# A change to a kernel

A Trainium2 kernel in raw Bass. Each change is traced through the code before it is run; then its result is given, and at the end why.

## The inputs

The reference program's inputs, by name, type and shape:

~~~text
L0_attn_inp: float32 [4, 2048, 512]
L0_attn_W_in: float32 [512, 2048]
L0_attn_conv_w: float32 [4, 1, 1024]
L0_attn_conv_b: float32 [1024]
L0_attn_W_x: float32 [1024, 32]
L0_attn_W_dt: float32 [1024, 1024]
L0_attn_b_dt: float32 [1024]
L0_attn_W_out: float32 [1024, 512]
L0_attn_A: float32 [1024, 16]
L0_attn_D: float32 [1024]
L0_ffn_W_r: float32 [512, 512]
L0_ffn_W_k: float32 [512, 512]
L0_ffn_W_v: float32 [512, 512]
L0_ffn_mu_r: float32 [512]
L0_ffn_mu_k: float32 [512]
~~~

## The kernel

This version passes the check below. Parts that the changes do not touch are left out, as marked.

~~~python
from contextlib import ExitStack
import concourse.bass as bass
from concourse import mybir
F32 = mybir.dt.float32
F32R = mybir.dt.float32r
ALU = mybir.AluOpType
ACT = mybir.ActivationFunctionType
P = 128
BATCH, SEQ, DM = 4, 2048, 512
DI, DS, KC = 1024, 16, 4
EPS = 1e-5
NB = DM // P
ND = DI // P
PAD_L, PAD_R = 1, 2
FT = 512
FJ = FT // P
# ... lines 17 to 23 left out
MC = SEQ // T
SG = 2
SD = 1
NG = DS // SG
NU = NG * ND
# ... lines 29 to 37 left out
def ffn_phase(nc, name, x_in, w_r, w_k, w_v, mu_r, mu_k, out, ahead, hT_pad=None):
# ... lines 39 to 41 left out
    with ExitStack() as ctx:
# ... lines 43 to 50 left out
        half = sb("half", [P, FJ])
# ... lines 52 to 143 left out
        def _(sp):
# ... lines 145 to 165 left out
            def body(b, c, i, left):
                if mixer and left == 2:
                    sp.wait_ge(s_xr, BATCH * FC)
                    sp.wait_ge(s_out, 16 * i)
                    for half in range(2):
                        columns = slice(half * DI, (half + 1) * DI)
# ... lines 172 to 194 left out
        def _(pool):
            nc.gpsimd.memset(ident[:, :], 0.0).then_inc(s_id, 1)
            nc.gpsimd.memset(half[:, :], -0.5).then_inc(s_id, 1)
# ... lines 198 to 203 left out
            def power(which, k):
                pool.wait_ge(s_ve, k + 1)
                nc.gpsimd.tensor_tensor(rstd[:, which], ve[:, which], half[:, :], ALU.pow).then_inc(s_rs, 1)
# ... lines 207 to 331 left out
        def _(dve):
# ... lines 333 to 358 left out
            def mixed(i, slot, n, lo, hi, done, low):
# ... lines 360 to 365 left out
                elif not (isinstance(i, int) and i == 0):
# ... lines 367 to 381 left out
            def centre(half):
                for c in range(2 * half, 2 * half + 2):
# ... lines 384 to 454 left out
        def _(pe):
            M = nc.tensor
            def turn_weights(nth, of=range(NB)):
                for g, n, c in groups(nth, of):
# ... lines 459 to 462 left out
                    elif nth == 1:
# ... lines 464 to 475 left out
            def turn1(i):
                def bank(f):
                    if f >= 2:
                        pe.wait_ge(s_tc, NB * i + f - 1)
                    elif isinstance(i, int) and i < 2:
                        pe.wait_ge(s_wc, (2 * i + 1) * NB - 1 + f)
                    elif mixer and not (isinstance(i, int) and i < 3):
# ... lines 483 to 486 left out
            def turn2(i, blocks=range(NB)):
                def bank(f):
                    if f >= 2:
                        pe.wait_ge(s_t2c, NB * i + f - 1)
                    elif isinstance(i, int) and i >= BATCH * FC - 2:
# ... lines 492 to 545 left out
            def w_in_means(half):
                for c in range(2 * half, 2 * half + 2):
                    if half:
# ... lines 549 to 576 left out
def mixer_phase(nc, hT_pad, xs_in, ahead, w_dt, w_out, w_k, mu_r, mu_k, bc_dram, w_in_dram, out):
# ... lines 578 to 581 left out
    LAST = BATCH * MC - 1
    with ExitStack() as ctx:
# ... lines 584 to 588 left out
        w_in_sb, w_x_sb = ahead.w_in, ahead.w_x
        cs = ahead.w_in.rearrange("p f (h s t) -> p (f h) s t", s=SG, t=T)
        w_u = sb("w_u", [P, NB, P])
        w_z = sb("w_z", [P, NB, P])
        w_d = sb("w_d", [P, ND, P])
        w_o = sb("w_o", [P, NW, DM])
        cw, cb, bdt, d_sb, a_sb = ahead.cw, ahead.cb, ahead.bdt, ahead.d, ahead.a
        hst = sb("hst", [P, ND, DS])
        hT = [ahead.hT0, sb("hT1", [P, NB, TH])]
        u = sb("u", [P, 2, ND, T])
        en = sb("en", [P, T])
        dl = sb("dl", [P, NL, T])
        du = sb("du", [P, 2, T])
        gy = sb("gy", [P, 2, ND, T])
        bs = sb("bs", [P, NG, SG, T])
        dbu = sb("dbu", [P, NM, SG, T])
        hc = sb("hc", [P, NC, SD, T])
        hx = sb("hx", [P, NX2, SD, T])
        hp = sb("hp", [P, NH, SG - SD, T])
        xo = sb("xo", [P, 2, DM])
        yt = sb("yt", [P, T])
        bc = yt[0:2 * DS, :]
        xl = hT[(LAST - 1) % 2]
        w_last = u[:, (LAST - 1) % 2]
        ps_y = [ctx.enter_context(nc.psum_tensor(f"mx_ps_y{n}", [P, 512], F32)) for n in range(2)]
        ps_c = ctx.enter_context(nc.psum_tensor("mx_ps_c", [P, 512], F32))
        ps_da = [ctx.enter_context(nc.psum_tensor(f"mx_ps_da{n}", [P, SD, T], F32)) for n in range(NA)]
        ps_m = [ctx.enter_context(nc.psum_tensor(f"mx_ps_m{n}", [P, 512], F32)) for n in range(NP)]
        s_id = sem("ident_made")
        s_wv = ahead.s_wv
        s_ws = sem("w_in_stored")
        s_wu = sem("w_in_slice_loaded")
        s_wz = sem("w_gate_slice_loaded")
        s_wd = sem("w_dt_slice_loaded")
        s_wo = [sem(f"w_out_slice_loaded{n}") for n in range(NW)]
        s_wl = sem("last_w_out_loaded")
        s_ht = [ahead.s_h0, sem("hT_loaded1")]
        s_pi = sem("input_in_psum")
        s_pz = sem("gate_in_psum")
        s_pb = sem("bc_in_psum")
        s_pd = sem("dt_in_psum")
        s_pq = sem("out_part_summed")
        s_po = sem("last_out_summed")
        s_c0 = sem("conv_tap0")
        s_cv = sem("conv_steps")
        s_cq = sem("conv_ready")
        s_u = sem("u_ready")
        s_bc = sem("bc_copied")
        s_bcd = sem("bc_stored")
        s_bl = [sem(f"b_loaded{n}") for n in range(NG // 2)]
        s_cl = [sem(f"c_loaded{n}") for n in range(NG // 2)]
        s_abs = sem("dt_abs")
        s_rl = sem("dt_relu")
        s_en = sem("dt_exp")
        s_sp = sem("dt_log")
        s_dl = sem("delta_ready")
        s_du = sem("du_ready")
        s_m1 = sem("dbu_ready")
        s_da = sem("da_ready")
        s_sc = sem("scanned")
        s_kd = sem("psum_state_kept")
        s_st = sem("sbuf_state_kept")
        s_m2 = sem("psum_states_times_c")
        s_m2x = sem("second_psum_states_times_c")
        s_rcx = sem("second_psum_states_summed")
        s_kdx = sem("second_psum_state_kept")
        s_pr = sem("sbuf_states_times_c")
        s_rc = sem("psum_states_summed")
        s_r = sem("sbuf_states_summed")
        s_zc = sem("z_copied")
        s_zs = sem("z_silu")
        s_yt = sem("y_token_major_copied")
        s_yd = sem("skip_in_psum")
        s_yb = sem("y_turned_back")
        s_g = sem("gated")
        s_x = sem("xs_loaded")
        s_xl = sem("last_xs_loaded")
        s_bz = sem("bc_cleared")
        s_ri = sem("residual_in_psum")
        s_o = sem("out_ready")
# ... lines 669 to 714 stand in the diff
            return sum(m < n for m in ALL_IN_PSUM)
        def step_to(n):
            k = 1
            while n - k in ALL_IN_PSUM:
                k += 1
            return k
        def last_in_sbuf(n):
            while n % NU in ALL_IN_PSUM:
                n -= 1
            return n
        def is0(i):
            return isinstance(i, int) and i == 0
        def due(units, n, i, lag=0):
            shifts = [s for s in (2, 1, 0, -1) if not isinstance(i, int) or 0 <= i + s <= LAST]
            return [(b, s) for s in shifts for b, at in enumerate(units) if at + lag == n - NU * s]
        def due_before(units, n, lag=0):
            return [(b, c) for c in (1, 0) for b, at in enumerate(units) if at + lag + NU * c == n]
        def due_after(units, n, lag=0):
            return [b for b, at in enumerate(units) if at + lag == NU + n]
        def y_sum(b):
            return ps_y[b % 2]
        def last_bank(j):
            return (ps_m[0], ps_m[1], ps_c, ps_y[0])[j]
        def in_bank(c, q):
            return ps_m[q % 2 if is0(c) else 0]
        def over_chunks(eng, prologue, body, epilogue=None):
            if prologue:
                prologue()
            for c in range(MC):
                body(c, c % 2, c == 0)
            with eng.Fori(1, BATCH - 1) as b:
                for c in range(MC):
                    body(MC * b + c, c % 2, c == 0)
            for c in range(MC):
                body(MC * (BATCH - 1) + c, c % 2, c == 0)
            if epilogue:
                epilogue()
        @block.sync
        def _(sp):
            def load_hT(b, c, par):
                sp.dma_start(hT[par][:, :, :], hT_pad[:, :, bass.ds(ROW * b + T * c, TH)]).then_inc(s_ht[par], 16)
            def spread(g, dst, done, first):
                rows = bc_dram[first + SG * g:first + SG * (g + 1), :].rearrange("s t -> (s t)")
                sp.dma_start(dst[:, g].rearrange("p s t -> p (s t)"),
                             rows.unsqueeze(0).to_broadcast([P, SG * T])).then_inc(done[g // 2], 16)
            def store_bc(i):
                sp.wait_ge(s_bc, 16 * (i + 1))
                sp.dma_start(bc_dram[:, :], bc[:, :]).then_inc(s_bcd, 16)
            def load_tile(i, j):
                sp.dma_start(xo[:, j % 2, :], xs_v[i][:, j, :]).then_inc(s_x, 16)
            def store_tile(i, j):
                sp.wait_ge(s_o, TJ * i + (j + 1))
                sp.dma_start(out_v[i][:, j, :], xo[:, j % 2, :]).then_inc(s_out, 16)
                if j < 2:
                    sp.wait_ge(s_out, 16 * (TJ * i + (j + 1)))
                    load_tile(i, j + 2)
                elif not (isinstance(i, int) and i == LAST - 1):
                    sp.wait_ge(s_out, 16 * (TJ * i + (j + 1)))
                    load_tile(i + 1, j - 2)
            def chunk(i, par, b_next, c_next):
                if not is0(i):
                    for j in range(TJ - 1):
                        store_tile(i - 1, j)
                sp.wait_ge(s_pz, ND * (i + 1))
                if not (isinstance(i, int) and i + 2 > LAST):
                    load_hT(b_next, c_next, par)
                else:
                    sp.dma_start(xl[:, :, 0:DM], xs_v[LAST]).then_inc(s_xl, 16)
                if not is0(i):
                    store_tile(i - 1, TJ - 1)
                store_bc(i + 1)
                sp.wait_ge(s_bcd, 16 * (i + 2))
                for g in range(NG):
                    sp.wait_ge(s_m1, NU * i + NU - NG + g + 1)
                    spread(g, bs, s_bl, 0)
                for g in range(NG):
                    sp.wait_ge(s_m2, NU * i + NU - NG + g + 1)
                    sp.wait_ge(s_pr, NU * i + NU - NG + g + 1)
                    spread(g, cs, s_cl, DS)
            load_hT(0, 1, 1)
# ... lines 795 to 803 left out
            sp.wait_ge(s_pi, NI)
            sp.wait_ge(s_ws, 16 * NB)
            for g in range(NG):
# ... lines 807 to 820 left out
            store_tile(LAST - 1, 0)
            sp.wait_ge(s_yb, ND * LAST)
            sp.wait_ge(s_du, ND * LAST)
            sp.dma_start(w_last[:, :, :], w_out_v).then_inc(s_wl, 16)
            for j in range(1, TJ):
                store_tile(LAST - 1, j)
# ... lines 827 to 829 left out
            sp.wait_ge(s_m2, NU * LAST + NU - NG + 4)
            sp.wait_ge(s_pr, NU * LAST + NU - NG + 4)
            sp.dma_start(ahead.tokens(0), out.rearrange("b (c j p) d -> (b c) p j d", c=FC, p=P)[0]).then_inc(ahead.s_x0, 16)
            sp.dma_start(ahead.tokens(1), w_k.rearrange("(o p) c -> p o c", p=P)).then_inc(ahead.s_wk, 16)
            for j in range(TJ):
                sp.wait_ge(s_o, TJ * LAST + (j + 1))
                sp.dma_start(out_v[LAST][:, j, :], xl[:, j, 0:DM]).then_inc(s_out, 16)
        @block.gpsimd
        def _(pool):
# ... lines 839 to 847 left out
            def times_b(i, n, k):
                b, g = divmod(n, NG)
# ... lines 850 to 853 left out
                if not (is0(i) and n < NM):
# ... lines 855 to 861 left out
            def times_c_sbuf(c, n):
                b, g = divmod(n, NG)
# ... lines 864 to 873 left out
            def prologue():
                for n in range(EARLIEST, 0):
                    for b, c in due_before(ADD_AT, n):
                        add_log(c, b)
                    for b, c in due_before(DU_AT, n):
                        delta_u(c, c, b)
            def body(i, par, first):
                for n in range(NU):
                    if is0(i) and n < 2:
                        times_b(i, n, 1)
                    elif n % 2 == 0:
                        times_b(i, n, 2)
                    for bb, s in due(DU_AT, n, i):
                        delta_u(i + s, (par + s) % 2, bb)
                    for m, s in due(TIMES_AT, n, i):
                        times_c(i + s, TIMES[m])
                    for bb, s in due(ADD_AT, n, i):
                        add_log(i + s, bb)
            def epilogue():
                for n in range(NU):
                    for m in due_after(TIMES_AT, n):
                        times_c(LAST, TIMES[m])
            over_chunks(pool, prologue, body, epilogue)
        @block.scalar
        def _(act):
            A = nc.scalar
            def load_w_u(c, b):
                if b == 0 and isinstance(c, int) and c == 1:
                    act.wait_ge(s_ws, 16 * NB)
                act.wait_ge(s_pi, NI * c + 2 * b)
                A.dma_start(w_u[:, :, :], w_in_dram[b]).then_inc(s_wu, 16)
            def load_w_z(c, b):
                if is0(c) and b == 0:
# ... lines 907 to 910 left out
            def load_w_d(c, b):
                if not (is0(c) and b == 0):
                    act.wait_ge(s_pd, ND * c + b)
                A.dma_start(w_d[:, :, :], w_dt_v[:, :, b * P:(b + 1) * P]).then_inc(s_wd, 16)
            def load_w_o(c, m):
                if isinstance(c, int) and c == LAST:
                    return
                if not (is0(c) and m < NW):
                    act.wait_ge(s_pq, TJ * ND * c + (m - NW + 1))
                A.dma_start(w_o[:, m % NW, :], w_out_v[:, m % ND, :]).then_inc(s_wo[m % NW], 16)
            def first_tap(c, cp, q):
                b, h = divmod(q, 2)
                act.wait_ge(s_pi, NI * c + (q + 1))
                if not (isinstance(c, int) and c < 2):
                    act.wait_ge(s_du, ND * (c - 2) + (b + 1))
                A.activation(u[:, cp, b, h * TI:(h + 1) * TI], in_bank(c, q)[:, 0:TI], ACT.Identity, bias=cb[:, b:b + 1],
                             scale=cw[:, 0, b:b + 1]).then_inc(s_c0, 1)
            def silu_u(c, cp, k):
                q = u[:, cp, SB * k:SB * (k + 1), :]
                act.wait_ge(s_cq, NI * c + 2 * SB * (k + 1))
                A.activation(q, q, ACT.Silu).then_inc(s_u, SB)
            def copy_y(c, b):
                act.wait_ge(s_r, NU * c + NG * (b + 1))
                if not (is0(c) and b == 0):
                    act.wait_ge(s_yb, ND * c + b)
                if b == 6 and not (isinstance(c, int) and c == LAST):
# ... lines 937 to 967 left out
            def copy_bc(c):
                act.wait_ge(s_pb, c + 1)
                if not is0(c):
                    act.wait_ge(s_yb, ND * (c - 1) + 6)
                    act.wait_ge(s_bcd, 16 * c)
                A.activation(bc[:, :], ps_c[0:2 * DS, :], ACT.Copy).then_inc(s_bc, 16)
            def relu(c, b):
                act.wait_ge(s_pd, ND * c + (b + 1))
                if not (is0(c) and b == 0):
                    act.wait_ge(s_dl, ND * c + b)
                A.activation(en[:, :], ps_m[1][:, :], ACT.Abs, bias=bdt[:, b:b + 1]).then_inc(s_abs, 1)
                A.activation(dl[:, b % NL, :], ps_m[1][:, :], ACT.Relu, bias=bdt[:, b:b + 1]).then_inc(s_rl, 1)
            def exp_neg(c, b):
                act.wait_ge(s_abs, ND * c + (b + 1))
                A.activation(en[:, :], en[:, :], ACT.Exp, scale=-1.0).then_inc(s_en, 1)
            def log(c, b):
                act.wait_ge(s_en, ND * c + (b + 1))
                A.activation(en[:, :], en[:, :], ACT.Ln, bias=1.0).then_inc(s_sp, 1)
            def keep(c, n):
                if in_psum(2 * n + 1):
                    return
                b, g = divmod(n, NG)
                act.wait_ge(s_sc, 2 * (NU * c + n + 1))
                A.activation(hst[:, b, SG * g + SD:SG * (g + 1)], hp[:, n % NH, :, T - 1], ACT.Copy).then_inc(s_st, step_to(n))
            def before(p):
                return max(q for q in range(p - 2 * NU, p) if DA_BANK[q % (2 * NU)] == DA_BANK[p])
            def bank_scanned(i, p):
                if not is0(i) or before(p) >= 0:
                    act.wait_ge(s_sc, 2 * NU * i + (before(p) + 1))
            def keep_psum(i, p):
                m = before(p)
                if is0(i) and m < 0:
                    return
                n = m // 2
                b, g = divmod(n % NU, NG)
                if m % 2 == 0:
                    act.wait_ge(s_m2, NU * i + (n + 1))
                    A.activation(hst[:, b, SG * g:SG * g + SD], ps_da[DA_BANK[p]][:, :, T - 1], ACT.Copy).then_inc(s_kd, 1)
                    act.wait_ge(s_kd, NU * i + (n + 1))
                else:
                    act.wait_ge(s_m2x, NE * i + extra(n) + 1)
                    A.activation(hst[:, b, SG * g + SD:SG * (g + 1)], ps_da[DA_BANK[p]][:, :, T - 1], ACT.Copy).then_inc(s_kdx, 1)
                    act.wait_ge(s_kdx, NE * i + extra(n) + 1)
            def decay(i, p):
                if in_psum(before(p)):
                    keep_psum(i, p)
                else:
                    bank_scanned(i, p)
                n, half = divmod(p, 2)
                b, g = divmod(n, NG)
                for k in range(SD):
                    s = SG * g + SD * half + k
                    ins = A.activation(ps_da[DA_BANK[p]][:, k, :], dl[:, b % NL, :], ACT.Exp, scale=a_sb[:, b, s:s + 1])
                ins.then_inc(s_da, 1)
            def prologue():
                load_w_d(0, 0)
                act.wait_ge(s_wv, 16 * 6)
                A.preload_act_table_set("silu_and_others")
                for n in range(EARLIEST, 0):
                    for b, c in due_before(IN_AT, n, TAPS):
                        first_tap(c, c, b)
                    if n == RELU_AT[0]:
                        A.preload_act_table_set("natural_log_exp_and_others")
                    for b, c in due_before(RELU_AT, n):
                        relu(c, b)
                        exp_neg(c, b)
                    for b, c in due_before(LOG_AT, n):
                        log(c, b)
                    for b, c in due_before(GATE_AT, n, ZCOPY):
                        copy_z(c, c, b)
                    for b, c in due_before(CLEAR_AT, n):
                        clear_bc(c)
                    for b, c in due_before(BC_COPY_AT, n):
                        copy_bc(c)
                    for b, c in due_before(WU_AT, n):
                        if c == 1:
                            load_w_u(c, b)
                    for b, c in due_before(WZ_AT, n):
                        load_w_z(c, b)
                    for b, c in due_before(WD_AT, n):
                        if b > 0:
# ... lines 1049 to 1077 stand in the diff
                        clear_bc(i + s)
                    for bb, s in due(BC_COPY_AT, n, i):
                        copy_bc(i + s)
                    for j, s in due(EVAC_AT, n, i):
                        copy_out(i + s, j)
                    for j, s in due(RES_AT, n, i):
                        if not (isinstance(i, int) and i + s == LAST):
                            residual(i + s, j)
                    for bb, s in due(RELU_AT, n, i):
                        exp_neg(i + s, bb)
                    for bb, s in due(LOG_AT, n, i):
                        log(i + s, bb)
                    for bb, s in due(WU_AT, n, i):
                        load_w_u(i + s, bb)
                    for bb, s in due(WZ_AT, n, i):
                        load_w_z(i + s, bb)
                    for bb, s in due(WD_AT, n, i):
# ... lines 1095 to 1111 stand in the diff
            over_chunks(act, prologue, body, epilogue)
        @block.vector
        def _(dve):
            V = nc.vector
            def conv(c, cp, q, step):
                b, h = divmod(q, 2)
                x = u[:, cp, b, h * TI:(h + 1) * TI]
                if step == 1:
                    dve.wait_ge(s_c0, NI * c + (q + 1))
                else:
                    dve.wait_ge(s_cv, (KC - 2) * NI * c + ((KC - 2) * q + step - 1))
                V.scalar_tensor_tensor(out=x, in0=in_bank(c, q)[:, step:step + TI], scalar=cw[:, step, b:b + 1],
                                       in1=x, op0=ALU.mult, op1=ALU.add).then_inc(s_cq if step == KC - 1 else s_cv, 1)
            def gated(c, cp, b):
                q = gy[:, cp, b, :]
                dve.wait_ge(s_zs, ND * c + (b + 1))
                dve.wait_ge(s_yb, ND * c + (b + 1))
                V.tensor_tensor(q, y_sum(b)[:, :], q, ALU.mult).then_inc(s_g, 1)
            def last_residual(j):
                dve.wait_ge(s_po, j + 1)
                dve.wait_ge(s_xl, 16)
                V.tensor_tensor(xl[:, j, 0:DM], last_bank(j)[:, :], xl[:, j, 0:DM], ALU.add).then_inc(s_o, 1)
            def scan(i, n, half, first):
                b, g = divmod(n, NG)
                p = 2 * n + half
                s = half
                dve.wait_ge(s_da, 2 * NU * i + (p + 1))
                da = ps_da[DA_BANK[p]][:, 0, :]
                V.tensor_tensor_scan(da if in_psum(p) else hp[:, n % NH, 0, :], da, dbu[:, n % NM, s, :],
                                     0.0 if first else hst[:, b, SG * g + s:SG * g + s + 1],
                                     ALU.mult, ALU.add).then_inc(s_sc, 1)
            def times_c(i, n):
                b, g = divmod(n, NG)
                dve.wait_ge(s_sc, 2 * NU * i + (2 * n + 1))
                if b == 0:
                    dve.wait_ge(s_cl[g // 2], 32 * (i + 1))
                if not (is0(i) and n < NC):
                    dve.wait_ge(s_rc, NU * i + (n - NC + 1))
                V.tensor_tensor(hc[:, n % NC, :, :], ps_da[DA_BANK[2 * n]][:, :, :], cs[:, g, 0:SD, :],
                                ALU.mult).then_inc(s_m2, 1)
            def times_c_second(i, n):
                g, e = n % NG, extra(n)
                dve.wait_ge(s_sc, 2 * NU * i + (2 * n + 2))
                if not (is0(i) and e < NX2):
                    dve.wait_ge(s_rcx, NE * i + (e - NX2 + 1))
                V.tensor_tensor(hx[:, e % NX2, :, :], ps_da[DA_BANK[2 * n + 1]][:, :, :], cs[:, g, SD:SG, :],
                                ALU.mult).then_inc(s_m2x, 1)
            def prologue():
                dve.wait_ge(s_wv, 16 * 6)
                for n in range(EARLIEST, 0):
                    for q, c in due_before(IN_AT, n, TAPS):
                        for step in range(1, KC):
                            conv(c, c, q, step)
            def finish(i, par, n):
                for b, s in due(YG_AT, n, i):
                    gated(i + s, (par + s) % 2, b)
            def taps(i, par, n, step):
                for q, s in due(IN_AT, n, i, TAPS):
                    conv(i + s, (par + s) % 2, q, step)
            def body(i, par, first):
                for n in range(NU):
                    if not first:
                        dve.wait_ge(s_st, NU * i + last_in_sbuf(n - NU) + 1)
                        if n == 0:
                            dve.wait_ge(s_kd, NU * i - 2)
                        if n == NU - 2:
                            dve.wait_ge(s_kd, NU * i)
                        if n in ALL_IN_PSUM[:1]:
                            dve.wait_ge(s_kdx, NE * i)
                    dve.wait_ge(s_m1, NU * i + (n + 1))
                    if not (is0(i) and n < NH):
                        dve.wait_ge(s_r, NU * i + last_in_sbuf(n - NH) + 1)
                    scan(i, n, 0, first)
# ... lines 1185 to 1195 stand in the diff
            def epilogue():
                for n in range(NU):
                    for b in due_after(YG_AT, n):
                        gated(LAST, LAST % 2, b)
                for j in range(TJ):
                    last_residual(j)
            over_chunks(dve, prologue, body, epilogue)
        @block.tensor
        def _(pe):
            M = nc.tensor
            def input_product(c, cp, q):
                b, h = divmod(q, 2)
                if is0(c):
                    if q >= 2:
                        pe.wait_ge(s_cq, q - 1)
                else:
                    pe.wait_ge(s_cq, NI * c + q)
                    if h == 0:
                        pe.wait_ge(s_wu, 16 * (ND * (c - 1) + b + 1))
                if q == 0:
                    pe.wait_ge(s_ht[cp], 8 * (c - cp) + 16)
                for f in range(NB):
                    w = w_in_sb[:, f, b * P:(b + 1) * P] if is0(c) else w_u[:, f, :]
                    ins = M.matmul(in_bank(c, q)[:, 0:TIH], w, hT[cp][:, f, h * TI:h * TI + TIH],
                                   start=(f == 0), stop=(f == NB - 1))
                ins.then_inc(s_pi, 1)
            def gate_product(c, cp, b):
                if is0(c) and b == 0:
                    pe.wait_ge(s_cq, NI)
                else:
                    pe.wait_ge(s_rl, ND * c + b)
                pe.wait_ge(s_wz, 16 * (ND * c + b + 1))
                for f in range(NB):
                    ins = M.matmul(ps_m[1][:, :], w_z[:, f, :], hT[cp][:, f, PAD_L:PAD_L + T],
                                   start=(f == 0), stop=(f == NB - 1))
                ins.then_inc(s_pz, 1)
            def bc_product(c, cp, part):
                ks = BC_K[part]
                if part == 0:
                    pe.wait_ge(s_bz, c + 1)
                pe.wait_ge(s_u, ND * c + (ks[-1] + 1))
                for k in ks:
                    ins = M.matmul(ps_c[0:2 * DS, :], w_x_sb[:, k, :], u[:, cp, k, :],
                                   start=False, stop=(k == ND - 1), skip_group_check=True)
                if ks[-1] == ND - 1:
                    ins.then_inc(s_pb, 1)
            def dt_product(c, cp, b, part):
                ks = DT_K[part]
                if part == 0:
                    pe.wait_ge(s_zc, ND * c + (b + 1))
                    pe.wait_ge(s_wd, 16 * (ND * c + b + 1))
                pe.wait_ge(s_u, ND * c + (ks[-1] + 1))
                for k in ks:
                    ins = M.matmul(ps_m[1][:, :], w_d[:, k, :], u[:, cp, k, :],
                                   start=(k == 0), stop=(k == ND - 1), skip_group_check=True)
                if ks[-1] == ND - 1:
                    ins.then_inc(s_pd, 1)
            def out_product(c, cp, m):
                j, b = divmod(m, ND)
                if b == 0:
                    pe.wait_ge(s_ri, TJ * c + (j + 1))
                if j == 0:
                    pe.wait_ge(s_g, ND * c + (b + 1))
                pe.wait_ge(s_wo[m % NW], 16 * (TJ * ND // NW * c + m // NW + 1))
                M.matmul(ps_c[:, :], gy[:, cp, b, j * P:(j + 1) * P], w_o[:, m % NW, :],
                         start=False, stop=(b == ND - 1), skip_group_check=True).then_inc(s_pq, 1)
            def last_out_product(j, b0, b1):
                if b0 == 0:
                    if j == 0:
                        pe.wait_ge(s_wl, 16)
                    elif j == 1:
                        pe.wait_ge(s_rl, ND * (LAST + 1))
                    elif j == 2:
                        pe.wait_ge(s_o, TJ * LAST)
                    else:
                        pe.wait_ge(s_g, ND * LAST + ND - 1)
                pe.wait_ge(s_g, ND * LAST + b1)
                for b in range(b0, b1):
                    ins = M.matmul(last_bank(j)[:, :], gy[:, LAST % 2, b, j * P:(j + 1) * P], w_last[:, b, :],
                                   start=(b == 0), stop=(b == ND - 1), skip_group_check=True)
                if b1 == ND:
                    ins.then_inc(s_po, 1)
            def turn_onto(b, pair, first):
                for k in range(SD):
                    for j in range(TJ):
                        ins = M.matmul(y_sum(b)[:, j * P:(j + 1) * P], pair[:, k, j * P:(j + 1) * P], ident[:, :],
                                       is_transpose=True, start=(first and k == 0 and j == 0), stop=False,
                                       skip_group_check=True)
                return ins
            def sum_psum_states(c, n):
                b, g = divmod(n, NG)
                if g == 0 and not (is0(c) and b < 2):
                    pe.wait_ge(s_g, ND * c + (b - 1))
                pe.wait_ge(s_m2, NU * c + (n + 1))
                turn_onto(b, hc[:, n % NC], g == 0).then_inc(s_rc, 1)
            def sum_states(c, n):
                b = n // NG
                if n in ALL_IN_PSUM:
                    e = extra(n)
                    pe.wait_ge(s_m2x, NE * c + e + 1)
                    turn_onto(b, hx[:, e % NX2], False).then_inc(s_rcx, 1)
                else:
                    pe.wait_ge(s_pr, NU * c + (n + 1))
                    turn_onto(b, hp[:, n % NH], False).then_inc(s_r, step_to(n))
            def turn_back(c, b):
                pe.wait_ge(s_yd, ND * c + (b + 1))
                for j in range(TJ):
                    ins = M.matmul(y_sum(b)[:, j * P:(j + 1) * P], yt[:, j * P:(j + 1) * P], ident[:, :],
                                   is_transpose=True, start=False, stop=(j == TJ - 1), skip_group_check=True)
                ins.then_inc(s_yb, 1)
            def prologue():
                for n in range(EARLIEST, 0):
                    for m, c in due_before(DT_AT, n):
                        dt_product(c, c, m // 3, m % 3)
                    for m, c in due_before(BC_AT, n):
                        pe.wait_ge(s_wv, 16 * 6)
                        bc_product(c, c, m)
                    for b, c in due_before(GATE_AT, n):
                        gate_product(c, c, b)
                    for q, c in due_before(IN_AT, n):
                        input_product(c, c, q)
                pe.wait_ge(s_id, 2)
            def body(i, par, first):
                for n in range(NU):
# ... lines 1320 to 1325 stand in the diff
                        out_product(i + s, (par + s) % 2, m)
                    for m, s in due(BC_AT, n, i):
                        bc_product(i + s, (par + s) % 2, m)
                    for m, s in due(DT_AT, n, i):
# ... lines 1330 to 1337 stand in the diff
                        sum_states(i - 1, NU + n - SUM_LAG)
                    if n >= SUMC_LAG:
                        sum_psum_states(i, n - SUMC_LAG)
                    elif not is0(i):
                        sum_psum_states(i - 1, NU + n - SUMC_LAG)
                    for b, s in due(BACK_AT, n, i):
                        turn_back(i + s, b)
            def epilogue():
                for n in range(BACK_AT[-1] + 1 - NU):
                    if n < SUM_LAG:
                        sum_states(LAST, NU + n - SUM_LAG)
                    if n < SUMC_LAG:
                        sum_psum_states(LAST, NU + n - SUMC_LAG)
                    for b in due_after(BACK_AT, n):
                        turn_back(LAST, b)
                    if n == 1:
                        for j in range(TJ - 1):
                            last_out_product(j, 6, 7)
                    if n == 2:
                        last_out_product(TJ - 1, 0, 3)
                    if n == 4:
                        last_out_product(TJ - 1, 3, 7)
                for j in range(TJ):
                    last_out_product(j, ND - 1, ND)
            over_chunks(pe, prologue, body, epilogue)
class Ahead:
    def __init__(self, nc, ctx, w_in, conv_w, conv_b, w_x, b_dt, d_vec, a_mat):
        def sb(n, shape):
            return ctx.enter_context(nc.sbuf_tensor(f"mx_{n}", shape, F32))
        def sem(n):
            return ctx.enter_context(nc.semaphore(f"mx_{n}"))
        self.w_in = sb("w_in", [P, NB, 2 * DI])
        self.w_in_dram = w_in
        self.hT0 = sb("hT0", [P, NB, TH])
        self.w_x = sb("w_x", [P, ND, 2 * DS])
        self.cw = sb("cw", [P, KC, ND])
        self.cb = sb("cb", [P, ND])
        self.bdt = sb("bdt", [P, ND])
        self.d = sb("d", [P, ND])
        self.a = sb("a", [P, ND, DS])
        self.vectors = (
            (self.cw[:, :, :], conv_w.rearrange("k o (f p) -> p (k o) f", p=P)),
            (self.cb[:, :], conv_b.rearrange("(f p) -> p f", p=P)),
            (self.bdt[:, :], b_dt.rearrange("(f p) -> p f", p=P)),
            (self.d[:, :], d_vec.rearrange("(f p) -> p f", p=P)),
            (self.a[:, :, :], a_mat.rearrange("(f p) n -> p f n", p=P)),
            (self.w_x[:, :, :], w_x.rearrange("(f p) n -> p f n", p=P)),
        )
        self.s_wv = sem("vectors_loaded")
        self.s_out = sem("xs_stored")
        self.s_ht = sem("hT_stored")
        self.s_h0 = sem("hT_loaded0")
        self.mu = self.cw[:, 0, :].rearrange("p (n f) -> p n f", n=2)
        self.s_mu = sem("mu_loaded")
        self.s_x2 = sem("x2_stored")
        self.s_x0 = sem("first_x_loaded")
        self.s_wk = sem("k_weight_loaded")
    def tokens(self, n):
        return self.w_in[:, n, :].rearrange("p (j d) -> p j d", j=FJ)
    def channels(self, n):
        return self.w_in[:, n, :].rearrange("p (f t) -> p f t", f=NB)
def program(nc, inp, w_in, conv_w, conv_b, w_x, w_dt, b_dt, w_out, a_mat, d_vec, w_r, w_k, w_v, mu_r, mu_k, out):
    xs = nc.dram_tensor("xs_scratch", (BATCH, SEQ, DM), F32).ap()
    x2 = nc.dram_tensor("x2_scratch", (BATCH, SEQ, DM), F32).ap()
    hT_pad = nc.dram_tensor("hT_scratch", (P, NB, BATCH * ROW), F32).ap()
    bc_dram = nc.dram_tensor("bc_scratch", (2 * DS, T), F32).ap()
    w_in_dram = nc.dram_tensor("w_in_scratch", (2 * ND, P, NB, P), F32).ap()
    with ExitStack() as ctx:
        ahead = Ahead(nc, ctx, w_in, conv_w, conv_b, w_x, b_dt, d_vec, a_mat)
        ffn_phase(nc, "f1", inp, w_r, w_k, w_v, mu_r, mu_k, xs, ahead, hT_pad)
        mixer_phase(nc, hT_pad, xs, ahead, w_dt, w_out, w_k, mu_r, mu_k, bc_dram, w_in_dram, x2)
        ffn_phase(nc, "f2", x2, w_r, w_k, w_v, mu_r, mu_k, out, ahead)
_INS = ["L0_attn_inp", "L0_attn_W_in", "L0_attn_conv_w", "L0_attn_conv_b", "L0_attn_W_x", "L0_attn_W_dt",
        "L0_attn_b_dt", "L0_attn_W_out", "L0_attn_A", "L0_attn_D", "L0_ffn_W_r", "L0_ffn_W_k", "L0_ffn_W_v",
        "L0_ffn_mu_r", "L0_ffn_mu_k"]
def kernel(**inputs):
    import numpy as np
    import concourse.bacc as bacc
    from concourse.bass_utils import run_bass_kernel_spmd
    nc = bacc.Bacc("TRN2", target_bir_lowering=False, num_devices=1, dynamic_dma_scratch_size=1024)
# ... lines 1418 to 1426 left out
~~~

## The check

Each version is built for the chip and then run in the instruction-level simulator with its race detector on. The run must end, and the outputs must be finite and agree with the reference within bounds. A version can fail by a data race, a semaphore race, a deadlock, NaN or inf, wrong values, a read of memory that it has not written, or a refusal by the build. The simulator fills memory that was never written with NaN and refuses most reads of bytes that still belong to an earlier tile.

## Change 1, to the kernel above

~~~diff
--- before.py
+++ after.py
@@ -669,46 +669,50 @@
         s_out = ahead.s_x2
         block = ctx.enter_context(nc.Block())
         NI = 2 * ND
-        IN_AT = [NG // 2 * q - NU - 13 for q in range(NI)]
-        GATE_AT = [NG * b - 12 for b in range(ND)]
-        DT_AT = [NG * b + d for b in range(ND) for d in (-10, -9, -8)]
-        DT_K = (range(0, 4), range(4, 5), range(5, 8))
-        BC_AT = [-15, -14, -13, -11]
-        BC_K = (range(0, 3), range(3, 5), range(5, 6), range(6, 8))
-        CLEAR_AT, BC_COPY_AT = [-16], [-9]
-        RELU_AT = [NG * b - 6 for b in range(ND)]
-        LOG_AT = [NG * b - 5 for b in range(ND)]
-        ADD_AT = [NG * b - 3 for b in range(ND)]
-        DU_AT = [NG * b - 2 for b in range(ND)]
+        IN_AT = [NG * b - NU + d for b in range(ND) for d in (-15, -10)]
+        GATE_AT = [NG * b - 11 for b in range(ND)]
+        DT_AT = [NG * b + d for b in range(ND) for d in (-9, -8, -7)]
+        DT_K = (range(0, 4), range(4, 6), range(6, 8))
+        BC_AT = [-14, -13, -12]
+        BC_K = (range(0, 3), range(3, 6), range(6, 8))
+        CLEAR_AT, BC_COPY_AT = [-15], [-9]
+        RELU_AT = [NG * b - 5 for b in range(ND)]
+        LOG_AT = [NG * b - 4 for b in range(ND)]
+        ADD_AT = [NG * b - 2 for b in range(ND)]
+        DU_AT = [NG * b - 1 for b in range(ND)]
         SB = ND // 4
         U_SILU_AT = [SB * NG * k - NU + 1 for k in range(ND // SB)]
         Z_SILU_AT = [SB * NG * k + 1 for k in range(ND // SB)]
         YT_AT = [NG * b + NG + 5 for b in range(ND)]
-        BACK_AT = [NG * b + NG + 5 for b in range(ND)]
-        YG_AT = [NG * b + NG + 6 for b in range(ND)]
-        OUT_AT = [NU + n for n in (-6, -5, -3, -3, 1, 1, 2, 9,
-                                   13, 13, 17, 17, 18, 19, 21, 21,
-                                   25, 25, 26, 27, 29, 29, 33, 33,
-                                   37, 37, 41, 41, 42, 43, 45, 45)]
+        BACK_AT = [NG * b + NG + 6 for b in range(ND)]
+        YG_AT = [NG * b + NG + 8 for b in range(ND)]
+        OUT_AT = [NU + n for n in (-6, -6, -5, -5, -4, -2, 2, 10,
+                                   14, 16, 18, 18, 19, 19, 20, 22,
+                                   26, 26, 27, 27, 28, 30, 32, 34,
+                                   38, 40, 42, 42, 43, 43, 44, 46)]
         RES_AT = [NU - 7] + [OUT_AT[ND * j - 1] + 2 for j in range(1, TJ)]
         EVAC_AT = [OUT_AT[ND * (j + 1) - 1] + 2 for j in range(TJ)]
-        WU_AT = [NG * b - 80 for b in range(ND)]
-        WZ_AT = [NG * b - 18 for b in range(ND)]
-        WD_AT = [NG * b - 14 for b in range(ND)]
+        WU_AT = [NG * b - 81 for b in range(ND)]
+        WZ_AT = [NG * b - 17 for b in range(ND)]
+        WD_AT = [NG * b - 13 for b in range(ND)]
         WO_AT = [n - NU + 1 for n in OUT_AT[-NW:]] + [n + 1 for n in OUT_AT[:-NW]]
         LAST_OUT_AT = {52: ((0, 0, 2),), 53: ((0, 2, 4),), 54: ((0, 4, 5), (1, 0, 1)), 55: ((1, 1, 3),),
                        56: ((1, 3, 5),), 57: ((2, 0, 2),), 58: ((2, 2, 4),), 59: ((2, 4, 5), (0, 5, 6)),
                        60: ((1, 5, 6), (2, 5, 6))}
         TAPS, ZCOPY = 1, 1
-        KEEP_LAG, SUMC_LAG, SUM_LAG = 1, 3, 4
+        SUMC_LAG, SUM_LAG = 3, 4
         TIMES = list(range(0, NU, 2))
         TIMES_AT = [n + 4 for n in TIMES]
         EARLIEST = WU_AT[0]
         DA_BANK = [p % NA for p in range(2 * NU)]
         ALL_IN_PSUM = (4, 5, 12, 13, 20, 21, 28, 29, 36, 37, 44, 45, 52, 53)
         NE = len(ALL_IN_PSUM)
-        def before_visit(n):
-            return any(n % NU == (at + 1) % NU for at in Z_SILU_AT)
+        def visit_in(n):
+            return n in Z_SILU_AT
+        def around_visit(p):
+            return any(2 * at + 2 <= p <= 2 * at + 6 for at in Z_SILU_AT)
+        def behind_visit(n):
+            return any(n == at + 2 for at in Z_SILU_AT)
         def in_psum(p):
             return p % 2 == 0 or p % (2 * NU) // 2 in ALL_IN_PSUM
         def extra(n):
@@ -1049,29 +1053,29 @@
                             load_w_d(c, b)
                     for k, c in due_before(U_SILU_AT, n):
                         silu_u(c, c, k)
+            def first_taps(i, par, n):
+                for q, s in due(IN_AT, n, i, TAPS):
+                    first_tap(i + s, (par + s) % 2, q)
             def body(i, par, first):
                 for n in range(NU):
                     b, g = divmod(n, NG)
                     if g == 0:
                         act.wait_ge(s_dl, ND * i + b + 1)
                     for half in range(2):
-                        if before_visit(n) and half == 0:
-                            continue
-                        decay(i, 2 * n + half)
-                        if half == 0 or before_visit(n):
+                        if not around_visit(2 * n + half):
+                            decay(i, 2 * n + half)
+                        if half == 0:
                             for bb, s in due(RELU_AT, n, i):
                                 relu(i + s, bb)
-                            for q, s in due(IN_AT, n, i, TAPS):
-                                first_tap(i + s, (par + s) % 2, q)
+                            if not visit_in(n - 1):
+                                first_taps(i, par, n)
                             for bb, s in due(YT_AT, n, i):
                                 copy_y(i + s, bb)
                                 skip(i + s, (par + s) % 2, bb)
-                    if n >= KEEP_LAG:
-                        keep(i, n - KEEP_LAG)
-                    elif not is0(i):
-                        keep(i - 1, NU + n - KEEP_LAG)
-                    if before_visit(n + 1):
-                        decay(i, 2 * n + 2)
+                    if n == 0 and not is0(i):
+                        keep(i - 1, NU - 1)
+                    elif n > 0 and not visit_in(n - 1):
+                        keep(i, n - 1)
                     for bb, s in due(GATE_AT, n, i, ZCOPY):
                         copy_z(i + s, (par + s) % 2, bb)
                     for bb, s in due(CLEAR_AT, n, i):
@@ -1095,17 +1099,24 @@
                         load_w_d(i + s, bb)
                     for m, s in due(WO_AT, n, i):
                         load_w_o(i + s, m)
-                    if due(Z_SILU_AT, n, i):
+                    if visit_in(n):
+                        decay(i, 2 * n + 2)
+                        keep(i, n)
+                        decay(i, 2 * n + 4)
+                        decay(i, 2 * n + 3)
+                        first_taps(i, par, n + 1)
                         A.preload_act_table_set("silu_and_others")
                         for k, s in due(Z_SILU_AT, n, i):
                             silu_z(i + s, (par + s) % 2, k)
                         for k, s in due(U_SILU_AT, n, i):
                             silu_u(i + s, (par + s) % 2, k)
                         A.preload_act_table_set("natural_log_exp_and_others")
+                        decay(i, 2 * n + 5)
+                        decay(i, 2 * n + 6)
             def epilogue():
                 for n in range(NU):
-                    if n < KEEP_LAG:
-                        keep(LAST, NU + n - KEEP_LAG)
+                    if n == 0:
+                        keep(LAST, NU - 1)
                     for b in due_after(YT_AT, n):
                         copy_y(LAST, b)
                         skip(LAST, LAST % 2, b)
@@ -1185,11 +1196,11 @@
                     if n - 1 in ALL_IN_PSUM:
                         times_c_second(i, n - 1)
                     taps(i, par, n, 1)
-                    if before_visit(n):
+                    if behind_visit(n):
                         times_c(i, n)
                     scan(i, n, 1, first)
                     taps(i, par, n, 2)
-                    if not before_visit(n):
+                    if not behind_visit(n):
                         times_c(i, n)
                     finish(i, par, n)
                     taps(i, par, n, 3)
@@ -1320,6 +1331,8 @@
                     if isinstance(i, int) and i == LAST:
                         for j, b0, b1 in LAST_OUT_AT.get(n, ()):
                             last_out_product(j, b0, b1)
+                    for q, s in due(IN_AT, n, i):
+                        input_product(i + s, (par + s) % 2, q)
                     for m, s in due(OUT_AT, n, i):
                         if isinstance(i, int) and i + s == LAST:
                             continue
@@ -1330,8 +1343,6 @@
                         dt_product(i + s, (par + s) % 2, m // 3, m % 3)
                     for b, s in due(GATE_AT, n, i):
                         gate_product(i + s, (par + s) % 2, b)
-                    for q, s in due(IN_AT, n, i):
-                        input_product(i + s, (par + s) % 2, q)
                     if n >= SUM_LAG:
                         sum_states(i, n - SUM_LAG)
                     elif not is0(i):
~~~

### Trace

1. The hunks, in order.
 - Schedule tables: IN_AT, GATE_AT, DT_AT, BC_AT, the lists from CLEAR_AT to DU_AT, BACK_AT, YG_AT, OUT_AT, WU_AT, WZ_AT and WD_AT move. KEEP_LAG goes. `before_visit` becomes `visit_in`, `around_visit` and `behind_visit`.
 - Scalar body: decays near a table visit leave the regular loop. Keep and first taps are special-cased.
 - Scalar visit: `decay(2n+2)`, `keep(n)`, `decay(2n+4)`, `decay(2n+3)`, first taps of n+1, table switch, silus, `decay(2n+5)`, `decay(2n+6)`. It touches `ps_da`, `s_da`, `s_kd`, `s_st`.
 - Scalar epilogue: keep with a literal lag.
 - Vector: `times_c` goes before the second scan two steps after a visit start.
 - Tensor: `input_product` moves before `out_product`.

2. Constants. DS=16 and SG=2 give NG=8; ND=8 gives NU=64. NI=16, SB=2, SEQ over four-chunk batches with `d` steps gives MC=SEQ//T; `due` uses NU=64 per chunk. `Z_SILU_AT` = 1, 17, 33, 49, and `visit_in` holds at those. The number of decay banks NA stands on an omitted line. Two `ps_y`, one `ps_c` and `ps_m[0]`, `ps_m[1]` leave three of eight banks, so NA=3 is consistent.

3. Is every decay still issued exactly once? For v=1, `around_visit` covers p=4..8, that is 2v+2 to 2v+6. Regular: p=2, 3 at n=1. The visit issues 4, 6, 5, then 7, 8. At n=2 both halves are skipped, at n=3 both, at n=4 only p=8 is skipped and p=9 is regular. The last visit v=49 covers 100..104. Each p appears once. The order, however, is 4, 6, 5: not ascending.

4. Does bank reuse survive that order? With three banks, p=6 reuses the bank of p=3; `bank_scanned` waits s_sc for scan 3. p=5 reuses the bank of p=2; `keep_psum` waits `s_m2` for unit 1, copies and increments `s_kd`. p=7 reuses p=4, with `s_m2` for unit 2. p=8 reuses p=5 by s_sc. The `s_kd` increments come in unit order (unit 1 at p=5, unit 2 at p=7), so `act.wait_ge(s_kd, NU * i + (n + 1))` still counts right. This closes.

5. Does keep run once per unit? At n=v, `keep(i, v-1)` runs, then the visit runs `keep(i, v)`; at n=v+1 it is skipped by `not visit_in(n - 1)`; at n=v+2 `keep(i, v+1)` follows. `keep(i, v)` waits s_sc 2(v+1), which scan(2v+1) supplies and which needs only decay(2v+1), already issued. No cycle.

6. Does the scan still wait for its own decay? The scan has `dve.wait_ge(s_da, 2 * NU * i + (p + 1))`, a count that assumes ascending decays. For v=1 in chunk i, decay(4) raises the count to 5, decay(6) to 6, and decay(5) to 7. Vector still scans 4, then 5, then 6. Scan(5) waits for 6, and decay(6) meets it while decay(5) may not have run. The count alone does not order scan(5) after the decay that fills its bank. Scan(6) waits for 7 and is sound; so are 7 and 8.

7. Does something else order scan(2v+3) after decay(2v+3)? Before the second scan, Vector calls `taps(i, par, n, 1)`, and `conv` step 1 waits `s_c0`. The visit puts `first_taps(i, par, n + 1)` after `decay(i, 2 * n + 3)`. ScalarE is strict FIFO according to the Trainium skill (TensorE page), so a completed first tap covers the earlier decay. IN_AT is 8b-79 and 8b-74; with TAPS=1 the taps fall at 8b-78 and 8b-73. Modulo 64 these include 2 (b=2, s=1), 18 (b=4, s=1), 34 (b=6, s=1) and 50 (b=0, s=2). Thus every n=v+1 has a tap when the shifted chunk exists, and the out-of-order pair is covered in early and middle chunks.

8. What happens when it does not exist? `due` filters with `0 <= i + s <= LAST` for a Python integer. The last batch is unrolled with integers: `body(MC * (BATCH - 1) + c, ...)`.
 For i=LAST-1, s=2 is excluded. At n=50, s=1 would need at+1=-14, and the largest entry of the tap list is 56-73=-17. So no tap exists at n=50.
 For i=LAST, both s=1 and s=2 are excluded; s=0 would need at+1=n≥0, which is absent. No tap exists at n=2, 18, 34 or 50.
 The visit still takes place, since `if visit_in(n):` looks at n alone, and it still issues 2v+2, 2v+4, 2v+3.

9. Do other Vector waits cover the gap at i=LAST-1, n=50, p=101? Before scan(101): `s_st` refers to units of the previous chunk; `s_kd` is tested only at n=0 and n=62; `s_m1` and `s_r` come from the multiply and the state sums, not from this decay. `scan(i, 50, 0)` waits s_da for 101 counts, that is decay(100). `times_c_second(i, 49)` does not run, 49 not being in ALL_IN_PSUM. `behind_visit(50)` is false, as 50 is v+1. `finish` comes after. Then scan(101) waits for count 102, met by decay(102).

10. Follow the two accesses. Scalar runs decay(102) into bank 0 once scan(99) has finished, then waits in `keep_psum` for `times_c` of unit 49, copies, and lets `A.activation(ps_da[...])` of p=101 write bank 2. Vector's `scan(i, 50, 1)` reads `ps_da[DA_BANK[101]]`, bank 2, with only decay(102) behind it. The write of decay(101) and the read of scan(101) are unordered. The PSUM page of the Trainium skill adds that ScalarE and VectorE on one bank and quadrant at once is a collision. Timing may let the decay finish during scan(100), so values could come out right, but no wait enforces it.

11. Could a deadlock come earlier? At v=1, `decay(2v+3)` needs times_c(v), which Vector issues at n=v after scan(2v+1). First taps at v+1 need the input product that Tensor issues at n=v, now ahead of its other work. `silu_u` for group k needs q up to 4k+3, whose tap is at 16k-65, two steps before the visit at 16k-63. `decay(2v+5)` needs times_c(v+1), after scan(2v+3), already fed. No cycle shows.

12. Remaining places. `ps_m[1]`: gate -11, copy -10, dt -9..-7, relu -5, next gate -3; `s_zc` and `s_rl` guard these. BC_K covers 0..7 with three parts and `CLEAR_AT` -15 is followed by BC -14 under `s_bz`. OUT ends at 46, evacuation 48, clear 49 on `ps_c`. YG for b falls at 8b+16, before `sum_psum_states` of b+2 at 8b+19, guarded by `s_g`. `input_product` keeps its `s_cq` and `s_wu` waits. WU at 8b-81 follows the second product of b-1 at 8b-82. These close.

13. Weighing. The swap of decays 2v+4 and 2v+3 lets a cumulative `s_da` wait be met by the wrong decay. Convolution taps hide it until the pipeline drains; at chunk LAST-1, unit 50, and at four visits of LAST, no ordering remains. The bank's write by Scalar against its read by Vector is the first fault expected, a data race on PSUM.

Verdict before the run: it fails with a data race (chance of passing: 9 in 100).

### Result

The version failed with a data race.

~~~text
PsumBankConflict: PSUM bank conflict (core 0): DVE READ(mx_ps_da2) and the earlier Activation READ(mx_ps_da2) both use PSUM bank 5, partitions 0-31, and nothing orders them: the earlier instruction is Activation instruction #6521 and engine DVE is only synchronized with Activation instructions through #6520.
Prior Instruction I-20919 : ACT Activation wait:S[mx_psum_states_times_c]>=946 out=[dt.float32@mx_hst_set+98:[[128, 128], [1, 1]]] in=[dt.float32@mx_ps_da2_set+511:[[512, 128], [512, 1]], 0, 1, 0] func=ActivationFunctionType.Copy  update:S[mx_psum_state_kept]++1
Current Instruction I-32983 : DVE TensorScalarPtr wait:S[mx_da_ready]>=1894 out=[dt.float32@mx_hp_set+1024:[[4096, 128], [1, 512]]] in=[dt.float32@mx_ps_da2_set:[[512, 128], [1, 512]], dt.float32@mx_hst_set+101:[[128, 128], [1, 1]], dt.float32@mx_dbu_set+2560:[[4096, 128], [1, 512]]] op0=AluOpType.mult reverse0=False op1=AluOpType.add reverse1=False apply_transpose=False is_tensor_scalar_addr=False is_scalar_tensor_tensor=True is_tensor_tensor_scan=True negate_second_output=False  update:S[mx_scanned]++1
~~~

## Trying a fix

Steps 8 to 10 found this. The wait 1894 is 128·14 + 102, so `scan(14, 50, 1)`, p=101; 946 is 64·14 + 50, `keep_psum` copying unit 49 inside `decay(i, 101)`. That decay makes count 1895, so the scan must wait one higher.

~~~diff
--- before.py
+++ after.py
@@ -1147,5 +1147,6 @@
                 p = 2 * n + half
                 s = half
-                dve.wait_ge(s_da, 2 * NU * i + (p + 1))
+                late = 1 if half == 1 and visit_in(n - 1) else 0
+                dve.wait_ge(s_da, 2 * NU * i + (p + 1 + late))
                 da = ps_da[DA_BANK[p]][:, 0, :]
                 V.tensor_tensor_scan(da if in_psum(p) else hp[:, n % NH, 0, :], da, dbu[:, n % NM, s, :],
~~~

The scan of p=2v+3 now waits for 2v+5 counts, which the third visit decay supplies, in every chunk and at all four visits. The visit keeps its order. `decay(2v+4)` needs only scan 2v+1 and `decay(2v+3)` only the product of unit v, so the higher count should bring no cycle. What remains is a second fault, hidden until now, in the moved tables or the last chunk's drain. Chance of passing: 80 in 100.

The patched version passed the check.

The pass confirms the race closed, with no deadlock or second fault behind it in the simulator; the patched version was not run on a chip. The patch cures the fault: the raised count names the decay that fills the scanned bank. It adds no spare order, since the swapped decay precedes that one on ScalarE, and gives up no part of the change. Putting the two decay lines in ascending order would be another place, but it would take back the swap.

## Why change 1 failed

A wait for a semaphore count covers an instruction only if the count cannot be reached before that instruction's increment, and the scan's wait assumed ascending decays. The kernel before the change issued them so.

The rule on banks is the Trainium skill's PSUM page: two engines on one bank and quadrant at once, reads included, collide. A chip would be harmed where the accesses overlap, and the scan could also take stale data.

The trace in hindsight. Steps 6 to 10 decided the case and hold: the count met by the wrong decay, the taps that hide the swap, and their absence at chunk LAST-1, unit 50. Step 13 named Scalar's write against Vector's read as the first fault; the reported pair was two reads, of which step 10 had listed the copy. Both pairs come from the same missing order.

Step 1 is wrong in one detail on which nothing turned: `BC_COPY_AT` does not move, but stays at -9.

Step 2 inferred three decay banks from the other PSUM allocations, the line that sets NA being left out; `mx_ps_da2` and 101 % 3 = 2 agree.

The failing run stopped before it could test the conflicts predicted in LAST itself. The pass of the patched version supports the closures of steps 11 and 12 in the simulator only.

To carry over. When a change reorders instructions that increment one shared semaphore, recheck each wait that uses the count to mean a particular instruction, including the last chunks, where the work that supplied an accidental second ordering is filtered out.
